# A change to a kernel

A Trainium2 kernel in raw Bass. Each change is traced through the code before it is run; then its result is given, and at the end why.

## The inputs

The reference program's inputs, by name, type and shape:

~~~text
x: float32 [50000, 128]
src: int32 [25000]
dst: int32 [25000]
edge_attr_16: float32 [25000, 16]
L0_gnn_W1: float32 [128, 256]
L0_gnn_b1: float32 [256]
L0_gnn_W2: float32 [256, 128]
L0_gnn_b2: float32 [128]
L1_gnn_w1l: float32 [128, 128]
L1_gnn_b1l: float32 [128]
L1_gnn_w1r: float32 [128, 128]
L1_gnn_w2l: float32 [128, 128]
L1_gnn_b2l: float32 [128]
L1_gnn_w2r: float32 [128, 128]
L2_gnn_lin_w: float32 [3, 128, 128]
L2_gnn_edge_w1: float32 [3, 16, 128]
L2_gnn_edge_b1: float32 [3, 128]
L2_gnn_edge_w2: float32 [3, 128, 128]
L2_gnn_edge_b2: float32 [3, 128]
L2_gnn_bias: float32 [3, 128]
L2_gnn_ln_w: float32 [3, 128]
L2_gnn_ln_b: float32 [3, 128]
L3_gnn_W_in: float32 [128, 128]
L3_gnn_a_src_in: float32 [2, 64]
L3_gnn_a_dst_in: float32 [2, 64]
L3_gnn_b_in: float32 [128]
L3_gnn_W_h: float32 [2, 128, 128]
L3_gnn_a_src_h: float32 [2, 2, 64]
L3_gnn_a_dst_h: float32 [2, 2, 64]
L3_gnn_b_h: float32 [2, 128]
L3_gnn_W_out: float32 [128, 128]
L3_gnn_a_src_out: float32 [2, 64]
L3_gnn_a_dst_out: float32 [2, 64]
L3_gnn_b_out: float32 [128]
~~~

## The kernel

This version passes the check below. Parts that the changes do not touch are left out, as marked.

~~~python
import concourse.bass as bass
from concourse import mybir
from contextlib import ExitStack
P = 128
N = 50000
E = 25000
D = 128
ED = 16
T = -(-E // P)
EP = T * P
QUADS = T // 4
QR = 4 * P
HALF = T // 2
NROW = EP + N
GW = D + 2
BIG = 1.0e30
FAR = 1.0e6
LN_EPS = 1e-5
PLAIN_QUADS = -(-N // QR)
PLAIN_TURNS = PLAIN_QUADS // 2
CARRY_ROW = {1: 0, 2: 32, 3: 64, 4: 96}
# ... lines 22 to 27 stand in the diff
class Steps:
    def __init__(self, sem, order, by=1, start=0, stages=KINDS, turns=QUADS):
        self.sem, self.order, self.by, self.start, self.stages, self.turns = sem, order, by, start, stages, turns
    def at(self, stage, turn, step=None):
        names = self.order.get(self.stages[stage], ())
        before = self.turns * sum(len(self.order.get(k, ())) for k in self.stages[:stage])
        k = 0 if step is None else names.index(step) + 1
        return turn * (self.by * len(names)) + (self.start + self.by * (before + k))
    def last(self, stage, turn, step):
        return self.at(stage, turn, step) - self.by * len(self.order[self.stages[stage]])
class Lagged:
    def __init__(self, sems, order, by=1):
        self.sems, self.order, self.by = sems, order, by
    def sem(self, q):
        return self.sems[q[2]]
    def at(self, q, step):
        m, c, _ = q
        k = self.by * len(self.order)
        return m * k + (c * k + self.by * (self.order.index(step) + 1))
# ... lines 47 to 52 left out
def gnn_program(nc, a, out):
    f32, i32, bf16 = mybir.dt.float32, mybir.dt.int32, mybir.dt.bfloat16
    ALU, ACT, AX = mybir.AluOpType, mybir.ActivationFunctionType, mybir.AxisListType
    ds = bass.ds
    ctx = ExitStack()
    with ctx:
        def sb(name, shape, dt=f32):
            return ctx.enter_context(nc.sbuf_tensor(name, shape, dt))
# ... lines 61 to 72 left out
        ident = sb("ident", [P, P])
        iota_row = sb("iota_row", [P, P])
        eps = sb("eps", [P, 1])
        ones_row, ones_bias = (sb(n, [P, P], bf16) for n in ("ones_row", "ones_bias"))
        w1 = sb("w1", [P, 256])
        w2 = sb("w2", [P, 2, D])
        b1 = sb("b1", [P, 2])
        w1l, w1r, w2l, w2r = (sb(n, [P, D]) for n in ("w1l", "w1r", "w2l", "w2r"))
        b1l = sb("b1l", [P, 1])
# ... lines 82 to 90 left out
        b2_r, b2l_r, lnw_r, lnb_r, gout_r, c2_r = (
            sb(n, [P, D]) for n in ("b2_r", "b2l_r", "lnw_r", "lnb_r", "gout_r", "c2_r"))
        bias_r = sb("bias_r", [P, D])
        rel, deg, wgcn, winv, wl2, dis2, te1, te2, te3, te4 = (
            sb(n, [P, T]) for n in ("rel", "deg", "wgcn", "winv", "wl2", "dis2", "te1", "te2", "te3", "te4"))
        idx_all, idx_l2, idx_dst, idx_x, idx_src = (
# ... lines 97 to 100 left out
        FI4 = sb("FI4", [HALF, 4, 2, P])
# ... lines 102 to 104 left out
        V = sb("V", [HALF, 6, 2, P])
        W4 = sb("W4", [HALF, 4, 2, P])
        HS = sb("HS", [HALF, 4, 2, P])
        ends = sb("ends", [HALF, 2, 12])
# ... lines 109 to 113 left out
        G = sb("G", [P, T, GW])
        NV = sb("NV", [P, 4, T])
        ES = sb("ES", [P, 2, T])
        PT = sb("PT", [P, 4, T])
        idx_slot = sb("idx_slot", [P, 8], i32)
        S = sb("S", [P, 8, P])
        LO = sb("LO", [P, 8, P])
        CR = sb("CR", [P, 2, GW])
# ... lines 122 to 127 stand in the diff
        M = XIN
        U = sb("U", [P, 4, D])
        GN = sb("GN", [P, 4, D])
        UT = sb("UT", [P, QR])
        OT = sb("OT", [P, QR])
        H1T = sb("H1T", [P, 2, QR])
        RO = sb("RO", [P, 4, GW])
        RB = sb("RB", [P, 4, D])
# ... lines 136 to 138 left out
        sd, rs, nb = (sb(n, [P, 4]) for n in ("sd", "rs", "nb"))
# ... lines 140 to 165 left out
        PNB = {k: [lend(11808 + 32 * k + 4 * b, 4) for b in (0, 1)] for k in (1, 2, 3)}
# ... lines 167 to 176 left out
        is_part = lend(2 * ROOM + 9200, 3)
        E8 = lend(2 * ROOM + 9300, 4, 8 * ED)
        node_val, node_src = (lend(2 * ROOM + 10000 + k * 2 * T, T, 2) for k in (0, 1))
# ... lines 180 to 185 stand in the diff
            return t.rearrange("p (j c) -> p j c", j=4)
        F_IN = {"F": [gated(S), gated(LO), gated(H1T), F4[:, :, :]],
                "FO": [gated(S), gated(LO), OWN[:, :, :], RO[:, :, :]]}
        F_HT = [UT, OT]
# ... lines 190 to 192 left out
        PS = ctx.enter_context(nc.psum_tensor("PS", [P, 8, 512], f32))
        def bank(b, w=D, k=4):
            return PS[:, b, 0:k * w].rearrange("p (j c) -> p j c", j=k)
        def sums_of(kind, h, j, w, rows=P):
# ... lines 197 to 207 left out
        def wide(v, n):
            return v.unsqueeze(2).to_broadcast([v.shape[0], v.shape[1], n])
        def on4(v):
            return v.unsqueeze(1).to_broadcast([P, 4, D])
# ... lines 212 to 221 left out
        p_ready = sem("p_ready")
        e_ld = sem("e_ld")
        e_split = Steps(sem("e_split"), {"E": ("high", "rest1", "mid", "rest2", "placed")}, 1, 0, ["E"], QUADS)
# ... lines 225 to 229 left out
        AGG = ("C1", "C2", "S1", "S2", "LA", "LB", "GA", "GZ")
        four = ("t3", "t2", "t1", "t0")
        def steps(name, order, by=1, start=0):
# ... lines 233 to 241 stand in the diff
        xin = steps("xin", {k: ("rows",) for k in ("C2", "S2", "LB", "GZ")}, 16)
        eas = steps("eas", {k: ("attr",) for k in ("LA", "LB")}, 16)
        st_t = steps("st_t", {k: ("table",) for k in KINDS if k != "GZ"}, 16)
        st_x = steps("st_x", {k: ("rows",) for k in ("X", "C2", "S1", "S2", "LB")}, 16)
# ... lines 246 to 265 stand in the diff
        vd2 = steps("vd2", {"LB": ("lnw", "lnb", "x", "stats", "aggr")})
        vd3 = steps("vd3", {"LB": ("rs", "nb")})
        ad2 = steps("ad2", {"LB": ("sd", "g")})
        BEHIND = {"S2": 2, "LB": 2}
# ... lines 270 to 274 left out
        m_v = Steps(sem("m_v"), {"mid": ("es", "max", "maxes", "own", "owns", "power", "weights")}, 1, 0, ["mid"], 0)
        m_a = Steps(sem("m_a"), {"mid": ("exp",)}, 1, 0, ["mid"], 0)
        def lagged(name, order, by=1):
            return Lagged([sem(f"{name}_{b}") for b in (0, 1)], order, by)
# ... lines 279 to 290 left out
        def beside(name, order, by=1, turns=PLAIN_QUADS):
# ... lines 292 to 306 left out
        LAST = QUADS - 1
# ... lines 308 to 315 left out
        def alone(eng, *waits):
            for _, value in waits:
                eng.compute_val(value)
            eng.wait_ge(c_pool, 13)
            for sm, value in waits:
                eng.wait_ge(sm, value)
        def ready(eng, *waits):
            waits = [(c.sem(q), c.at(q, step)) for c, q, step in waits if q is not None]
            if len(waits) == 1:
                eng.wait_ge(*waits[0])
            elif waits:
                alone(eng, *waits)
        LAGS = 3
        def plain_stage(eng, body):
            for i in range(6):
                body(i // 2, i % 2)
            with eng.Fori(3, PLAIN_TURNS - 1) as m:
                for b in (0, 1):
# ... lines 334 to 339 stand in the diff
        def by_fours(eng, body, ahead):
            whole = PLAIN_QUADS // 4
            for k in range(4):
                body(0, k)
# ... lines 344 to 396 left out
                dve.wait_ge(gat[j].sem, gat[j].at(s, LAST, "rows"))
# ... lines 398 to 460 left out
            pe.wait_ge(m_v.sem, m_v.at(0, mid, "own"))
# ... lines 462 to 482 left out
        def _(sp):
# ... lines 484 to 527 left out
                    sp.wait_ge(gat[j].sem, gat[j].at(0, m, "rows"))
# ... lines 529 to 565 left out
            def beside_gathers(s):
                ph = ATTENTION.index(s)
                kind = BESIDE[ph]
                def at(m, k):
                    if isinstance(m, int):
                        return min((4 * m + k) * QR, N - QR)
                    return m * (4 * QR) + k * QR
                def load(m, k):
                    if not isinstance(m, int) or m:
                        used, step = (f_t, "turn") if kind == "F" else (f_v, "sum")
# ... lines 576 to 579 left out
                def store(m, k):
                    if isinstance(m, int) and 4 * m + k == PLAIN_QUADS - 1:
                        sp.wait_ge(f_st[k - 1].sem, f_st[k - 1].at(ph, m, "rows"))
                    sp.wait_ge(f_v.sem, f_v.at(ph, quad_of(m, k), "rows" if kind == "F" else "sum"))
                    if kind == "F":
                        sp.dma_start(plain_rows(TAB[s + 1], at(m, k) + EP), F_OUT[k % 2][:, :, :]).then_inc(f_st[k].sem, 16)
                    else:
                        sp.dma_start(plain_rows(out, at(m, k)), F_SUM[k][:, :, :]).then_inc(f_st[k].sem, 16)
                def step(m, k):
                    here, behind = shifted(m, k, 0), shifted(m, k, 4)
# ... lines 590 to 596 left out
            for s, kind in STAGES[1:]:
# ... lines 598 to 604 left out
                def quad(n):
                    return LAST - n if isinstance(n, int) else n * (-1) + LAST
                def load_attr(n):
# ... lines 608 to 614 stand in the diff
                    sp.dma_start(OWNS[h][:, :, 0:w], quad_rows(OWN_SRC[s], quad(n))).then_inc(own[h].sem, 16)
                def load_x(n):
                    first = isinstance(n, int) and n == 0
                    used = vd2 if kind == "LB" and not first else vd
                    sp.wait_ge(used.sem, used.at(s, n) if first else used.last(s, n, "x"))
                    sp.dma_start(XIN[:, :, :], quad_rows(X_SRC[s], quad(n))).then_inc(xin.sem, 16)
                def store_x(n):
                    if kind in ("C2", "S2", "LB"):
                        made = vd2 if kind == "LB" else vd
                        sp.wait_ge(made.sem, made.at(s, n, "x"))
                        sp.dma_start(quad_rows(X_DST[s], quad(n)), RB[:, :, :]).then_inc(st_x.sem, 16)
                def store(n):
                    astep, rows = {"C2": ("g", GN[:, :, :]), "C1": ("rows", RO[:, :, 0:D]),
                                   "S1": ("rA", RO[:, :, 0:D]), "S2": ("rows", RO[:, :, 0:D]),
                                   "LA": ("rows", RO[:, :, 0:D]), "LB": ("rows", RO[:, :, :]),
                                   "GA": ("rows", RO[:, :, :])}[kind]
                    done = ad_t if kind in ad_t.order else ad
                    sp.wait_ge(done.sem, done.at(s, n, astep))
                    sp.dma_start(quad_rows(TAB[s + 1], quad(n)), rows).then_inc(st_t.sem, 16)
                    if kind == "S1":
                        sp.wait_ge(vd.sem, vd.at(s, n, "rB"))
                        sp.dma_start(quad_rows(X_DST[s], quad(n)), RB[:, :, :]).then_inc(st_x.sem, 16)
                if kind == "LB":
# ... lines 638 to 653 left out
                    for n in (LAST - 2, LAST - 1, LAST):
                        turn(n)
                    store_x(LAST)
# ... lines 657 to 667 stand in the diff
                        load_x(n + 1)
# ... lines 669 to 675 stand in the diff
                            store(k)
                if kind in eas.order:
# ... lines 678 to 806 left out
                    pool.wait_ge(own[b].sem, own[b].at(s, m, "rows"))
# ... lines 808 to 841 left out
        def _(dve):
            v = nc.vector
            count = [0]
            def link(ins):
                count[0] += 1
                ins.then_inc(p_dve, 1)
                dve.wait_ge(p_dve, count[0])
# ... lines 849 to 854 left out
            FI, A, last, cm0, lm1, lm0, lm = FI4[:, 0], A4[:, 0], V[:, 0], V[:, 1], V[:, 2], V[:, 3], V[:, 4]
# ... lines 856 to 895 left out
                last_ = v.scalar_tensor_tensor(W4[:, 3, b], LMB[:, b, :], cb[:, 1, b:b + 1], HS[:, 1, b],
                                               ALU.add, ALU.max)
# ... lines 898 to 905 stand in the diff
                for k in (0, 1):
                    link(v.tensor_tensor(avt, WX[:, l, 0:D], av[2 * l + k], ALU.mult))
                    link(v.tensor_reduce(WX[:, l, D + 2 * k:D + 2 * k + 2], avt.rearrange("p (h c) -> p h c", h=2),
                                         AX.X, ALU.add))
# ... lines 910 to 938 left out
            dve.wait_ge(p_p, 3)
            v.tensor_copy(deg[:, :], PS[:, 0, 0:T])
# ... lines 941 to 946 stand in the diff
            v.memset(relK[:, :], -1.0)
            link(v.tensor_scalar(keep[:, :], relL[:, :], 1.0, None, ALU.is_equal))
            def of_tile(t, j):
                return t.rearrange("p (q j) -> p j q", j=4)[:, j, :]
            for j in (3, 2, 1, 0):
                for i in range(j + 1, 5):
                    row = CARRY_ROW[i]
# ... lines 954 to 1012 left out
            def hidden(q):
                if q is None:
                    return
                ready(dve, (q_p[1], q, "h1b"))
                done(q, 1, v.tensor_scalar(PH1[:, 1, :], PS[:, 2, :], b1[:, 1:2], 0.0, ALU.add, ALU.max))
# ... lines 1018 to 1033 left out
            def rows(q, t):
                if q is None:
                    return
                ready(dve, (q_p[3], q, f"r{t}"), (q_st[f"t{t}"], earlier(q, 1), f"t{t}"))
                done(q, 3, v.tensor_copy(PR[t], pair(6)))
# ... lines 1039 to 1043 left out
                    dve.wait_ge(gat[j].sem, gat[j].at(0, m, "rows"))
# ... lines 1045 to 1057 left out
                dve.wait_ge(ad.sem, ad.at(0, turn_of(q), "sd"))
# ... lines 1059 to 1103 left out
            dve.wait_ge(p_a, 2)
            link(v.reciprocal(wgcn[:, :], te3[:, :]))
            link(v.reciprocal(te4[:, :], te4[:, :]))
# ... lines 1107 to 1112 stand in the diff
                weight = {"C": wgcn, "S": winv}.get(KINDS[s][0])
                dve.wait_ge(agg.sem, agg.at(s, n, "t0") - 2)
                if j == 3:
# ... lines 1116 to 1118 left out
                    firsts = FS[:, h, :].rearrange("p (i c) -> p i c", c=FIRSTS + 32)[:, :, 0]
# ... lines 1120 to 1136 left out
            def messages(s, n, h):
                dve.wait_ge(pd_e.sem, pd_e.at(s, n, "em"))
                for j in (3, 2, 1, 0):
                    dve.wait_ge(gat[j].sem, gat[j].at(s, n, "rows"))
                    t = n * (-4) + (4 * LAST + j)
                    row = G[:, ds(t, 1), 0:D]
                    v.scalar_tensor_tensor(row, row, wl2[:, ds(t, 1)], bank(5)[:, j:j + 1, :],
                                           ALU.mult, ALU.add).then_inc(mprod.sem, 1)
            def step(s, n, ins, name, *meanwhile):
# ... lines 1146 to 1148 left out
                alone(dve, (vd.sem, vd.at(s, n, name)))
            def sums(s, n, x_, k="", w1_=(), w2_=()):
# ... lines 1151 to 1155 left out
                i.then_inc(vd.sem, 1)
                for work in w2_:
                    work()
            def coef(s, n, k="", w1_=()):
# ... lines 1160 to 1165 stand in the diff
            def finish(s, kind, n, h, ahead, turn=0):
                Q4 = n * (-4) + 4 * LAST
                s3, s2, s1, s0 = ahead
                if kind in ONE_BANK:
# ... lines 1170 to 1189 stand in the diff
                    dve.wait_ge(ad.sem, ad.last(s, n, "g"))
# ... lines 1191 to 1205 stand in the diff
                    step(s, n, v.tensor_tensor(U4, A, own4, ALU.add), "comb", s3)
                    dve.wait_ge(xin.sem, xin.at(s, n, "rows"))
                    dve.wait_ge(st_x.sem, st_x.at(s, n))
                    dve.wait_ge(ad.sem, ad.last(s, n, "g"))
# ... lines 1210 to 1222 left out
                    dve.wait_ge(hself.sem, hself.at(s, n, "own"))
                    if kind == "GA":
                        dve.wait_ge(pd.sem, pd.last(s, n, "uT"))
                    step(s, n, v.tensor_tensor(U4, A, own4, ALU.add), "comb", s3)
# ... lines 1227 to 1236 left out
                        step(s, n, v.tensor_tensor(U[:, :, :], U[:, :, :], on4(gout_r[:, :]), ALU.add), "bias")
                        dve.wait_ge(xin.sem, xin.at(s, n, "rows"))
# ... lines 1239 to 1245 left out
            def finish_lb(s, n, h, ahead):
                s3, s2, s1, s0 = ahead
# ... lines 1248 to 1257 left out
                    dve.wait_ge(ad2.sem, ad2.at(s, n - 2, "sd"))
# ... lines 1259 to 1276 left out
                    dve.wait_ge(ad.sem, ad.at(s, n, "sd"))
# ... lines 1278 to 1283 left out
                    dve.wait_ge(xin.sem, xin.at(s, n - 1, "rows"))
# ... lines 1285 to 1299 left out
            def beside_gathers(s):
                ph = ATTENTION.index(s)
                kind = BESIDE[ph]
                def rows(m, k):
                    dve.wait_ge(f_r.sem, f_r.at(ph, quad_of(m, k), "rows"))
                    if not isinstance(m, int) or 4 * m + k > 1:
                        q, b = shifted(m, k, 2)
                        dve.wait_ge(f_st[b].sem, f_st[b].at(ph, q, "rows"))
                    v.tensor_copy(F_OUT[k % 2][:, :, :], pair(2 + 2 * (k % 2))).then_inc(f_v.sem, 1)
                def bias(m, k):
                    dve.wait_ge(f_x[k].sem, f_x[k].at(ph, m, "rows"))
                    v.tensor_tensor(F_X[k], F_X[k], on4(gout_r[:, :]), ALU.add).then_inc(f_v.sem, 1)
                def total(m, k):
                    dve.wait_ge(f_in[k].sem, f_in[k].at(ph, m, "rows"))
                    dve.wait_ge(f_v.sem, f_v.at(ph, quad_of(m, k), "bias"))
# ... lines 1315 to 1317 left out
                def step(m, k):
# ... lines 1319 to 1324 left out
            for s, kind in STAGES:
                if kind == "X":
                    continue
                if kind in ATTENDED:
                    beside_gathers(s)
# ... lines 1330 to 1335 stand in the diff
                    if kind == "LB":
                        finish_lb(s, n, h, ahead)
# ... lines 1338 to 1358 left out
        def _(pe):
# ... lines 1360 to 1362 left out
            def mm(o, l, r, start=True, stop=True):
                return nc.tensor.matmul(o, l, r, start=start, stop=stop)
# ... lines 1365 to 1371 left out
            for b in (0, 1):
                turn(PS[0:HALF, 5, b:b + 1], crow[0:1, HALF * b:HALF * b + HALF])
# ... lines 1374 to 1380 stand in the diff
                i = turn(PS[0:1, 5, HALF * b:HALF * b + HALF], V[:, 2, b, P - 1:P])
            i.then_inc(p_p, 1)
            pe.wait_ge(c_load, LOADED)
            pe.wait_ge(p_ready, 1)
            def turn4(o, rows):
                for j in range(4):
                    i = turn(o[:, P * j:P * j + P], rows[:, j, :])
                return i
            def rows4(o, hT, w):
                for j in range(4):
                    i = mm(o[:, j, :], hT[:, P * j:P * j + P], w)
                return i
# ... lines 1393 to 1404 left out
            def hidden(q, half):
                if q is None:
                    return
                ready(pe, (q_a[1], q, "gT"))
                mm(PS[:, 1 + half], w1[:, P * half:P * half + P], PT1[:, :]).then_inc(q_p[1].sem(q), 1)
# ... lines 1410 to 1435 left out
            def rows(q):
                if q is None:
                    return
                ready(pe, (q_a[3], q, "gT"), (q_v[3], earlier(q, 1), "r8"))
                rows4(pair(6), PT3, WX[:, 0, 0:GW]).then_inc(q_p[3].sem(q), 1)
# ... lines 1441 to 1444 left out
                alone(pe, (e_split.sem, e_split.at(0, turn_of(q), "placed")))
# ... lines 1446 to 1474 left out
            def tile(s, n, h, j, between=None):
# ... lines 1476 to 1481 left out
                        pe.wait_ge(mprod.sem, mprod.at(s, n, "t0"))
# ... lines 1483 to 1487 left out
                        pe.wait_ge(vd.sem, vd.at(s, n, "comb") - 2 * len(vd.order[kind]))
# ... lines 1489 to 1491 left out
                def rows_of(i):
                    if kind in ("LA", "LB"):
                        pe.wait_ge(mprod.sem, mprod.at(s, n, f"t{i}"))
                    elif kind not in ATTENDED:
                        pe.wait_ge(gat[i].sem, gat[i].at(s, n, "rows"))
                    return G[:, ds(n * (-4) + (4 * LAST + i), 1), 0:w].rearrange("p t c -> p (t c)")
                pe.wait_ge(sel.sem, sel.at(s, n, f"t{j}"))
                if j == 3:
# ... lines 1500 to 1502 left out
                    r.then_inc(rsum.sem, 1)
# ... lines 1504 to 1507 left out
            def carries(s, n, h):
# ... lines 1509 to 1511 left out
                pe.wait_ge(carry.sem, carry.at(s, n, "firsts"))
                for i in (3, 2, 1, 0):
                    closes = i == 0 or (i == 1 and kind not in ONE_BANK)
                    r = mm(sums_of(kind, h, i, w), LO[0:high, 4 * h + i, :], CR[0:high, h, 0:w], False, closes)
# ... lines 1516 to 1557 stand in the diff
                    pe.wait_ge(ad.sem, ad.at(s, n, "n"))
                    turn4(PS[:, 6], GN).then_inc(pd.sem, 1)
                elif kind == "GA":
                    for t in ahead:
                        t()
                    pe.wait_ge(vd.sem, vd.at(s, n, "norm"))
                    turn4(PS[:, 4], U).then_inc(pd.sem, 1)
# ... lines 1565 to 1570 stand in the diff
                    pe.wait_ge(done.sem, done.at(s, n, name))
                o, w = (bank(7), linw[:, s - 4, :]) if KINDS[s] == "LA" else (pair(6, GW + 2), WX[:, s - 7, :])
                i = mm(o[:, 3 - j, :], OT[:, P * (3 - j):P * (3 - j) + P], w)
                if j == 0:
                    i.then_inc(pd.sem, 1)
            def tail_turn(s, n):
# ... lines 1577 to 1580 left out
                turn4(PS[:, 6 if KINDS[s] == "LB" else 4], GN).then_inc(pd.sem, 1)
            def tail_rows(s, n):
                pe.wait_ge(ad_t.sem, ad_t.at(s, n, "gT"))
# ... lines 1584 to 1587 left out
            def beside_gathers(s):
# ... lines 1589 to 1592 left out
                    pe.wait_ge(f_in[k].sem, f_in[k].at(ph, m, "rows"))
# ... lines 1594 to 1596 left out
                def rows(m, k):
                    n = quad_of(m, k)
                    pe.wait_ge(f_a.sem, f_a.at(ph, n, "hT"))
                    if not isinstance(m, int) or 4 * m + k > 1:
                        pe.wait_ge(f_v.sem, f_v.at(ph, n - 2, "rows"))
                    rows4(pair(2 + 2 * (k % 2)), F_HT[k % 2], WX[:, ph + 1, 0:GW]).then_inc(f_r.sem, 1)
                def step(m, k):
                    here, behind = shifted(m, k, 0), shifted(m, k, 1)
# ... lines 1605 to 1609 left out
            for s, kind in STAGES:
                if kind == "X":
                    continue
# ... lines 1613 to 1621 stand in the diff
                    behind = BEHIND.get(kind, QUADS)
                    def next_carries():
                        if at < LAST:
# ... lines 1625 to 1674 left out
        def _(act):
            def f(o, i, fn, **kw):
                return nc.scalar.activation(o, i, fn, **kw)
# ... lines 1678 to 1705 left out
            def hidden(q):
                if q is None:
                    return
                ready(act, (q_p[1], q, "h1a"))
                f(PH1[:, 0, :], PS[:, 1, :], ACT.Relu, bias=b1[:, 0:1]).then_inc(q_a[1].sem(q), 1)
# ... lines 1711 to 1780 left out
            def weighted(s, n, *tiles):
                for j in tiles:
                    t = n * (-4) + (4 * LAST + j)
                    for h in (0, 1):
                        row = G[:, ds(t, 1), 64 * h:64 * h + 64].rearrange("p t c -> p (t c)")
                        f(row, row, ACT.Copy, scale=PT[:, h, ds(t, 1)])
                    f(G[:, ds(t, 1), D:GW].rearrange("p t c -> p (t c)"),
                      PT[:, 0:2, ds(t, 1)].rearrange("p h t -> p (t h)"), ACT.Copy).then_inc(mprod.sem, 1)
            def carried(s, n, h, *tiles):
                w = GW if KINDS[s] in ATTENDED else D
                kind = KINDS[s]
                for j in tiles:
                    if j == 3:
                        act.wait_ge(rsum.sem, rsum.at(s, n, "rows"))
                        f(CR[0:FIRSTS, h, 0:w], first_sums(kind, w), ACT.Copy).then_inc(carry.sem, 1)
                    if j == 0:
                        row = CARRY_ROW[4]
                        act.wait_ge(agg.sem, agg.at(s, n, "t0"))
# ... lines 1799 to 1834 stand in the diff
                    sqrts(s, n)
                    ahead(0)
                    if at > 1:
# ... lines 1838 to 1845 left out
                elif kind == "LA":
# ... lines 1847 to 1855 left out
                    f(OT[:, :], PS[:, 6, :], ACT.Relu, scale=lnw_c[:, l:l + 1],
                      bias=lnb_c[:, l:l + 1]).then_inc(ad_t.sem, 1)
# ... lines 1858 to 1882 left out
                elif kind == "GA":
# ... lines 1884 to 1886 left out
                    act.wait_ge(pd.sem, pd.at(s, n, "uT"))
                    f(OT[:, :], PS[:, 4, :], ACT.Relu, bias=gb_c[:, s - 8:s - 7]).then_inc(ad.sem, 1)
                else:
                    ahead(3, 2)
# ... lines 1891 to 1896 stand in the diff
                act.wait_ge(pd.sem, pd.at(s, n, "rows"))
                f(RO[:, :, :], pair(6), ACT.Copy).then_inc(done.sem, 1)
                f(NV[:, :, ds(Q4, 4)].rearrange("p k j -> p j k"), pair(6, GW + 2)[:, :, D:GW + 2],
                  ACT.Copy).then_inc(done.sem, 1)
            def tail_turned(s, n):
                act.wait_ge(pd.sem, pd.at(s, n, "gT"))
                f(OT[:, :], PS[:, 6 if KINDS[s] == "LB" else 4, :], ACT.Copy).then_inc(ad_t.sem, 1)
            def tail_out(s, n):
                if KINDS[s] in ("S2", "LA"):
                    act.wait_ge(st_t.sem, st_t.at(s, n))
                    act.wait_ge(pd.sem, pd.at(s, n, "rows"))
                    f(RO[:, :, 0:D], bank(7), ACT.Copy).then_inc(ad_t.sem, 1)
                else:
                    attention_rows(s, n, ad_t)
            def beside_gathers(s):
# ... lines 1912 to 1914 left out
                def turned(m, k):
                    act.wait_ge(f_t.sem, f_t.at(ph, quad_of(m, k), "turn"))
                    f(F_HT[k % 2][:, :], PS[:, k % 2, :], ACT.Relu, bias=gb_c[:, ph:ph + 1]).then_inc(f_a.sem, 1)
                by_fours(act, turned, 0)
            for s, kind in STAGES:
                if kind == "X":
                    continue
# ... lines 1922 to 1927 stand in the diff
                    def next_tiles(*tiles):
                        for j in tiles:
# ... lines 1930 to 1974 left out
~~~

## The check

Each version is built for the chip and then run in the instruction-level simulator with its race detector on. The run must end, and the outputs must be finite and agree with the reference within bounds. A version can fail by a data race, a semaphore race, a deadlock, NaN or inf, wrong values, a read of memory that it has not written, or a refusal by the build. The simulator fills memory that was never written with NaN and refuses most reads of bytes that still belong to an earlier tile.

## Change 1, to the kernel above

~~~diff
--- before.py
+++ after.py
@@ -22,6 +22,8 @@
 FIRSTS = CARRY_ROW[3] + 1
 BIAS = 32
 ONE_BANK = ('C1', 'C2', 'S1', 'S2', 'LA', 'LB')
+TURNED = ("C1", "S1")
+LEAD = 2
 ATTENDED = ("GA", "GZ")
 PARTS = [(w, e) for w in range(3) for e in range(3)][:8]
 KINDS = ["X", "C1", "C2", "S1", "S2", "LA", "LA", "LB", "GA", "GA", "GA", "GZ"]
@@ -122,6 +124,7 @@
         FS = sb("FS", [P, 2, 3 * FIRSTS + 96])
         relK = sb("relK", [P, T])
         keep = sb("keep", [1, T])
+        relB = sb("relB", [P, T])
         OWN = sb("OWN", [P, 4, GW])
         F4 = sb("F4", [P, 4, GW])
         XIN = sb("XIN", [P, 4, D])
@@ -180,6 +183,7 @@
         e_rest = lend(2 * ROOM + 9300 + 512, 2, 4 * ED)
         LBU = (U[:, :, :], OWN[:, :, 0:D])
         OWNS = (OWN, F4)
+        UTB = (UT[:, :], U[:, :, :].rearrange("p j c -> p (j c)"))
         def gated(t):
             return t[:, :, :].rearrange("p s c -> p (s c)")[:, 0:4 * GW].rearrange("p (j c) -> p j c", j=4)
         def rowwise(t):
@@ -233,9 +237,13 @@
             return Steps(sem(name), order, by, start)
         gat = [steps(f"gat{j}", {k: ("rows",) for k in KINDS}, 16) for j in range(4)]
         sel = steps("sel", {k: four for k in AGG})
-        rsum = steps("rsum", {k: ("rows",) for k in AGG})
+        rsum = steps("rsum", {k: ("rows",) for k in AGG if k not in TURNED})
         agg = steps("agg", {k: ("t0",) for k in AGG}, 1, 2)
-        carry = steps("carry", {k: ("firsts", "t0") for k in AGG})
+        carry = steps("carry", {k: ("firsts", "t0") for k in AGG if k not in TURNED})
+        summed = steps("summed", {k: four for k in TURNED})
+        scaled_own = steps("scaled_own", {"C1": ("own",)})
+        own_turned = steps("own_turned", {"S1": ("oT",)})
+        own_kept = steps("own_kept", {"S1": ("oT",)})
         mprod = steps("mprod", {"LA": four, "LB": four, "GA": ("quad",), "GZ": four}, 1, 4)
         own = [Steps(sem(f"own{b}"), {k: ("rows",) for k in ("C1", "C2", "S1", "S2", "GA", "GZ")}, 16, 0, KINDS,
                      (QUADS + 1 - b) // 2) for b in (0, 1)]
@@ -246,20 +254,20 @@
         st_o = [[sem(f"st_o{h}{j}") for j in range(4)] for h in (0, 1)]
         vd = steps("vd", {
             "X": ("stats", "aggr", "rs", "nb"),
-            "C1": ("own", "comb", "h1b"),
+            "C1": ("h1b",),
             "C2": ("own", "comb", "x", "stats", "aggr", "rs", "nb"),
-            "S1": ("comb", "rB"),
+            "S1": ("rB",),
             "S2": ("comb", "x", "stats", "aggr", "rs", "nb"),
             "LA": ("stats", "aggr", "rs", "nb"),
             "LB": ("stats", "aggr", "rs", "nb"),
             "GA": ("den", "comb", "dene", "rden", "norm"),
             "GZ": ("den", "comb", "dene", "rden", "norm", "bias", "x")})
         pd = steps("pd", {
-            "C1": ("uT", "h1a", "h1b", "rows"), "S1": ("oT", "uT", "hT", "rA", "rB"), "S2": ("gT", "rows"),
+            "C1": ("h1a", "h1b", "rows"), "S1": ("hT", "rA", "rB"), "S2": ("gT", "rows"),
             "LA": ("nT", "rows"), "LB": ("gT", "rows"), "GA": ("uT", "rows")}, 1, 4)
         ad = steps("ad", {
-            "X": ("sd", "g"), "C1": ("uT", "h1a", "rows"), "C2": ("sd", "g"),
-            "S1": ("oT", "uT", "hT", "rA"), "S2": ("sd", "g"),
+            "X": ("sd", "g"), "C1": ("h1a", "rows"), "C2": ("sd", "g"),
+            "S1": ("hT", "rA"), "S2": ("sd", "g"),
             "LA": ("sd", "n"), "LB": ("sd", "n"),
             "GA": ("uT", "rows", "nv")})
         ad_t = steps("ad_t", {"S2": ("gT", "rows"), "LB": ("gT", "rows", "nv"), "LA": ("nT", "rows")})
@@ -334,6 +342,16 @@
                     body(m, b)
             for i in range(2 * PLAIN_TURNS - 2, PLAIN_QUADS + LAGS):
                 body(i // 2, i % 2)
+        def by_quads(eng, body, ahead, behind=0):
+            for n in range(-ahead, 2):
+                body(n, n % 2, n // 2)
+            with eng.Fori(1, LAST // 2 - 1) as m:
+                for b in (0, 1):
+                    body(m * 2 + b, b, m)
+            for n in range(LAST - 2, LAST + 1 + behind):
+                body(n, n % 2, n // 2)
+        def among(n, by=0):
+            return not isinstance(n, int) or 0 <= n + by <= LAST
         def turn_of(q):
             m, c, _ = q
             return m + c if c else m
@@ -608,7 +626,7 @@
                     alone(sp, (pd_e.sem, pd_e.at(s, n) if isinstance(n, int) and n == 0 else pd_e.last(s, n, "rT")))
                     sp.dma_start(eat[:, :], EAT[:, ds(quad(n) * QR, QR)]).then_inc(eas.sem, 16)
                 def load_own(n, h):
-                    used, step = {"S1": (pd, "oT")}.get(kind, (vd, "comb"))
+                    used, step = {"S1": (own_turned, "oT"), "C1": (agg, "t0")}.get(kind, (vd, "comb"))
                     first = isinstance(n, int) and n < 2
                     sp.wait_ge(used.sem, used.at(s, 0) if first else used.at(s, n - 2, step))
                     w = GW if kind in ATTENDED else D
@@ -657,11 +675,13 @@
                     store(LAST - 1)
                     store(LAST)
                     continue
-                lag = {"S2": 2, "LA": 1, "GA": 1}.get(kind, 0)
+                lag = {"C1": 3, "S1": 1, "S2": 2, "LA": 1, "GA": 1}.get(kind, 0)
                 def turn(n, h):
-                    at = n if isinstance(n, int) else 2
+                    at = n if isinstance(n, int) else 3
                     if kind in eas.order and at < LAST - 2:
                         load_attr(n + 3)
+                    if kind == "C1" and at >= lag:
+                        store(n - lag)
                     if kind in own[h].order and at < LAST - 1:
                         load_own(n + 2, h)
                     if kind in xin.order and at < LAST:
@@ -669,7 +689,7 @@
                     store_x(n)
                     if kind == "GZ":
                         return
-                    if at >= lag:
+                    if kind != "C1" and at >= lag:
                         store(n - lag)
                     if at == LAST:
                         for k in range(LAST - lag + 1, LAST + 1):
@@ -898,8 +918,10 @@
             link(last_)
             v.scalar_tensor_tensor(V[:, 1], W4[:, 3], 1.0, W4[:, 2], ALU.add, ALU.subtract)
             link(v.tensor_tensor(V[:, 0], W4[:, 2], W4[:, 1], ALU.subtract))
-            v.tensor_scalar_max(V[:, 2], V[:, 0], 0.0)
+            link(v.tensor_scalar_max(V[:, 2], V[:, 0], 0.0))
+            link(v.scalar_tensor_tensor(ends[:, :, 9:10], V[:, 2, :, P - 1:P], 1.0, ends[:, :, 8:9], ALU.add, ALU.mult))
             v.tensor_copy(V[:, 3], dst2)
+            v.tensor_scalar_add(V[:, 5], ends[:, :, 9:10].to_broadcast([HALF, 2, P]), -1.0)
             v.tensor_copy(V[:, 4], srcraw[:, :, :]).then_inc(p_v, 1)
             dve.wait_ge(c_load, LOADED)
             for l in range(4):
@@ -941,6 +963,7 @@
             v.tensor_copy(rel[:, :], PS[:, 1, 0:T])
             v.tensor_copy(te3[:, :], PS[:, 3, 0:T])
             v.tensor_copy(idx_src[:, :], PS[:, 4, 0:T])
+            v.tensor_copy(relB[:, :], PS[:, 6, 0:T])
             v.tensor_copy(relL[:, :], PS[0:1, 5, 0:T])
             link(v.tensor_scalar(te2[:, :], PS[:, 2, 0:T], -FAR, FAR, ALU.mult, ALU.add))
             link(v.scalar_tensor_tensor(relL[:, :], relL[:, :], 1.0, cont[:, :], ALU.add, ALU.mult))
@@ -1107,6 +1130,8 @@
             link(v.tensor_tensor(wl2[:, :], te4[:, :], te2[:, :], ALU.mult))
             link(v.reciprocal(winv[:, :], deg[:, :]))
             link(v.reciprocal(dis2[:, :], dis2[:, :]))
+            link(v.tensor_copy(te3[:, :], idx_dst[:, :]))
+            link(v.scalar_tensor_tensor(dis2[:, :], te3[:, :], FAR / 2, dis2[:, :], ALU.is_lt, ALU.mult))
             v.memset(te4[:, 0:1], 0.0).then_inc(p_ready, 1)
             def select(s, n, h, j):
                 Q4 = n * (-4) + 4 * LAST
@@ -1160,6 +1185,46 @@
                 dve.wait_ge(ad.sem, ad.at(s, n, "sd" + k))
                 step(s, n, v.reciprocal(rs[:, :], sd[:, :]), "rs" + k, *w1_)
                 v.scalar_tensor_tensor(nb[:, :], mv[:, :, 0], -1.0, rs[:, :], ALU.mult, ALU.mult).then_inc(vd.sem, 1)
+            def select_turned(s, n, h, j):
+                Q4 = n * (-4) + 4 * LAST
+                weight = {"C1": wgcn, "S1": winv}[KINDS[s]]
+                dve.wait_ge(agg.sem, agg.at(s, n, "t0") - 2)
+                v.tensor_scalar(S[:, 4 * h + j, :], iota_row[:, :], rel[:, ds(Q4 + j, 1)], weight[:, ds(Q4 + j, 1)],
+                                ALU.is_equal, ALU.mult).then_inc(sel.sem, 1)
+            def carried_rows(n, h):
+                Q4 = n * (-4) + 4 * LAST
+                v.tensor_tensor(LO[:, 4 * h:4 * h + 4, :], iota_row[:, :].unsqueeze(1).to_broadcast([P, 4, P]),
+                                wide(relB[:, ds(Q4, 4)], P), ALU.is_equal)
+            def sums_turned(s, n, h, more):
+                dve.wait_ge(agg.sem, agg.at(s, n, "t0"))
+                for j in (3, 2, 1, 0):
+                    alone(dve, (summed.sem, summed.at(s, n) if j == 3 else summed.at(s, n, f"t{j + 1}")))
+                    from_ = UTB[1 - h][:, 0:1] if j == 3 else UTB[h][:, P * j + P:P * j + P + 1]
+                    v.scalar_tensor_tensor(UTB[h][:, P * j:P * j + P], LO[:, 4 * h + j, :], from_,
+                                           PS[:, 2 * h, P * j:P * j + P], ALU.mult, ALU.add).then_inc(summed.sem, 1)
+                    more(j)
+            def turned_stage(s, kind):
+                def body(n, h, m):
+                    def more(j):
+                        if among(n, 3):
+                            select_turned(s, n + 3, 1 - h, j)
+                    if among(n, 1):
+                        sums_turned(s, n + 1, 1 - h, more)
+                    if kind == "C1" and among(n):
+                        dve.wait_ge(pd.sem, pd.at(s, n, "h1b"))
+                        v.tensor_scalar(H1T[:, 1, :], PS[:, 6, :], b1[:, 1:2], 0.0, ALU.add,
+                                        ALU.max).then_inc(vd.sem, 1)
+                    if among(n, 3):
+                        carried_rows(n + 3, 1 - h)
+                    if kind == "S1" and among(n):
+                        dve.wait_ge(pd.sem, pd.at(s, n, "rB"))
+                        dve.wait_ge(st_x.sem, st_x.at(s, n))
+                        v.tensor_tensor(RB[:, :, :], bank(4), on4(b2l_r[:, :]), ALU.add).then_inc(vd.sem, 1)
+                for n in (0, 1):
+                    for j in (3, 2, 1, 0):
+                        select_turned(s, n, n, j)
+                    carried_rows(n, n)
+                by_quads(dve, body, 1)
             def aggregated(s, n):
                 dve.wait_ge(agg.sem, agg.at(s, n, "t0"))
                 dve.wait_ge(carry.sem, carry.at(s, n, "t0"))
@@ -1170,20 +1235,11 @@
                     A, U4, own4 = bank(2 * h), U[:, :, :], OWNS[h][:, :, 0:D]
                 else:
                     A, U4, own4 = all_sums(h), by_bank(U[:, :, :]), by_bank(OWNS[h][:, :, 0:D])
-                if kind in ("C1", "C2"):
+                if kind == "C2":
                     dve.wait_ge(own[h].sem, own[h].at(s, turn, "rows"))
                     ins = v.tensor_tensor(own4, own4, wide(dis2[:, ds(Q4, 4)], D), ALU.mult)
                     step(s, n, ins, "own")
-                    if kind == "C1":
-                        dve.wait_ge(pd.sem, pd.last(s, n, "uT"))
                     aggregated(s, n)
-                if kind == "C1":
-                    v.tensor_tensor(U4, A, own4, ALU.add).then_inc(vd.sem, 1)
-                    for work in (s3, s2, s1, s0):
-                        work()
-                    dve.wait_ge(pd.sem, pd.at(s, n, "h1b"))
-                    v.tensor_scalar(H1T[:, 1, :], PS[:, 6, :], b1[:, 1:2], 0.0, ALU.add, ALU.max).then_inc(vd.sem, 1)
-                elif kind == "C2":
                     step(s, n, v.tensor_tensor(U4, A, own4, ALU.add), "comb", s3)
                     dve.wait_ge(xin.sem, xin.at(s, n, "rows"))
                     dve.wait_ge(st_x.sem, st_x.at(s, n))
@@ -1191,15 +1247,6 @@
                     step(s, n, v.tensor_tensor(RB[:, :, :], U[:, :, :], XIN[:, :, :], ALU.add), "x", s2)
                     sums(s, n, RB, "", (s1,), (s0,))
                     coef(s, n)
-                elif kind == "S1":
-                    dve.wait_ge(pd.sem, pd.last(s, n, "uT"))
-                    aggregated(s, n)
-                    v.tensor_copy(U4, A).then_inc(vd.sem, 1)
-                    for work in (s3, s2, s1, s0):
-                        work()
-                    dve.wait_ge(pd.sem, pd.at(s, n, "rB"))
-                    dve.wait_ge(st_x.sem, st_x.at(s, n))
-                    v.tensor_tensor(RB[:, :, :], bank(4), on4(b2l_r[:, :]), ALU.add).then_inc(vd.sem, 1)
                 elif kind == "S2":
                     dve.wait_ge(own[h].sem, own[h].at(s, turn, "rows"))
                     aggregated(s, n)
@@ -1330,6 +1377,9 @@
                     attention_middle(dve, v, link, s)
                     if kind == "GZ":
                         dve.wait_ge(m_v.sem, m_v.at(0, ATTENTION.index(s), "weights"))
+                if kind in TURNED:
+                    turned_stage(s, kind)
+                    continue
                 def quad(n, h, s=s, kind=kind, turn=0):
                     more = not isinstance(n, int) or n < LAST - 1
                     ahead = [(lambda j=j: select(s, n + 2, h, j)) if more else (lambda: None) for j in (3, 2, 1, 0)]
@@ -1374,7 +1424,7 @@
                 i = turn(PS[0:HALF, 6, b:b + 1], brow[0:1, HALF * b + 1:HALF * b + HALF + 1])
             i.then_inc(p_p, 1)
             pe.wait_ge(p_v, 3)
-            for c, t in enumerate((V[:, 1], V[:, 2], FI4[:, 0], V[:, 3], V[:, 4])):
+            for c, t in ((0, V[:, 1]), (1, V[:, 2]), (2, FI4[:, 0]), (3, V[:, 3]), (4, V[:, 4]), (6, V[:, 5])):
                 for b in (0, 1):
                     turn(PS[:, c, HALF * b:HALF * b + HALF], t[:, b, :])
             for b in (0, 1):
@@ -1516,42 +1566,9 @@
                 r.then_inc(agg.sem, 1)
             def finish(s, kind, n, h, m, ahead):
                 t3, t2, t1, t0, carry4 = ahead
-                if kind == "C1":
-                    t3()
-                    pe.wait_ge(vd.sem, vd.at(s, n, "comb"))
-                    turn4(PS[:, 4], U).then_inc(pd.sem, 1)
-                    t2()
-                    t1()
-                    t0()
-                    pe.wait_ge(ad.sem, ad.at(s, n, "uT"))
-                    mm(PS[:, 5, :], w1[:, 0:P], UT[:, :]).then_inc(pd.sem, 1)
-                    mm(PS[:, 6, :], w1[:, P:2 * P], UT[:, :]).then_inc(pd.sem, 1)
-                    carry4()
-                    pe.wait_ge(ad.sem, ad.at(s, n, "h1a"))
-                    pe.wait_ge(vd.sem, vd.at(s, n, "h1b"))
-                    for j in range(4):
-                        for k in (0, 1):
-                            i = mm(bank(7)[:, j, :], H1T[:, k, P * j:P * j + P], w2[:, k, :], k == 0, k == 1)
-                    i.then_inc(pd.sem, 1)
-                elif kind == "C2":
+                if kind == "C2":
                     for t in ahead:
                         t()
-                elif kind == "S1":
-                    pe.wait_ge(own[h].sem, own[h].at(s, m, "rows"))
-                    turn4(PS[:, 5], OWNS[h][:, :, 0:D]).then_inc(pd.sem, 1)
-                    t3()
-                    pe.wait_ge(vd.sem, vd.at(s, n, "comb"))
-                    turn4(PS[:, 4], U).then_inc(pd.sem, 1)
-                    t2()
-                    t1()
-                    t0()
-                    pe.wait_ge(ad.sem, ad.at(s, n, "uT"))
-                    mm(PS[:, 6, :], w1l[:, :], UT[:, :], True, False)
-                    mm(PS[:, 6, :], w1r[:, :], OT[:, :], False, True).then_inc(pd.sem, 1)
-                    carry4()
-                    pe.wait_ge(ad.sem, ad.at(s, n, "hT"))
-                    rows4(bank(7), H1T[:, 0, :], w2l[:, :]).then_inc(pd.sem, 1)
-                    rows4(bank(4), H1T[:, 0, :], w2r[:, :]).then_inc(pd.sem, 1)
                 elif kind == "LA":
                     for t in ahead:
                         t()
@@ -1565,6 +1582,56 @@
                 else:
                     for t in ahead:
                         t()
+            def sums_turned(s, n, h, m):
+                def rows_of(j):
+                    return G[:, ds(n * (-4) + (4 * LAST + j), 1), 0:D].rearrange("p t c -> p (t c)")
+                for j in (3, 2, 1, 0):
+                    pe.wait_ge(sel.sem, sel.at(s, n, f"t{j}"))
+                    pe.wait_ge(gat[j].sem, gat[j].at(s, n, "rows"))
+                    i = mm(PS[:, 2 * h, P * j:P * j + P], rows_of(j), S[:, 4 * h + j, :], j == 3,
+                           KINDS[s] == "S1" and j == 0)
+                if KINDS[s] == "C1":
+                    pe.wait_ge(scaled_own.sem, scaled_own.at(s, n, "own"))
+                    for j in (3, 2, 1, 0):
+                        i = mm(PS[:, 2 * h, P * j:P * j + P], OWNS[h][:, j, 0:D], ident[:, :], False, j == 0)
+                i.then_inc(agg.sem, 1)
+            def turned_stage(s, kind):
+                def hidden(n, h):
+                    pe.wait_ge(summed.sem, summed.at(s, n, "t0"))
+                    if kind == "C1":
+                        mm(PS[:, 5, :], w1[:, 0:P], UTB[h]).then_inc(pd.sem, 1)
+                        mm(PS[:, 6, :], w1[:, P:2 * P], UTB[h]).then_inc(pd.sem, 1)
+                    else:
+                        mm(PS[:, 6, :], w1l[:, :], UTB[h], True, False)
+                        pe.wait_ge(own_kept.sem, own_kept.at(s, n, "oT"))
+                        mm(PS[:, 6, :], w1r[:, :], OT[:, :], False, True).then_inc(pd.sem, 1)
+                def own_turn(n, h, m):
+                    pe.wait_ge(own[h].sem, own[h].at(s, m, "rows"))
+                    turn4(PS[:, 5], OWNS[h][:, :, 0:D]).then_inc(own_turned.sem, 1)
+                def rows(n):
+                    if kind == "C1":
+                        pe.wait_ge(ad.sem, ad.at(s, n, "h1a"))
+                        pe.wait_ge(vd.sem, vd.at(s, n, "h1b"))
+                        for j in range(4):
+                            for k in (0, 1):
+                                i = mm(bank(7)[:, j, :], H1T[:, k, P * j:P * j + P], w2[:, k, :], k == 0, k == 1)
+                        i.then_inc(pd.sem, 1)
+                    else:
+                        pe.wait_ge(ad.sem, ad.at(s, n, "hT"))
+                        rows4(bank(7), H1T[:, 0, :], w2l[:, :]).then_inc(pd.sem, 1)
+                        pe.wait_ge(vd.sem, vd.at(s, n))
+                        rows4(bank(4), H1T[:, 0, :], w2r[:, :]).then_inc(pd.sem, 1)
+                def body(n, h, m):
+                    if among(n):
+                        hidden(n, h)
+                    if among(n, LEAD):
+                        sums_turned(s, n + LEAD, h, m + 1)
+                    if kind == "S1" and among(n, 1):
+                        own_turn(n + 1, 1 - h, m + h)
+                    if among(n):
+                        rows(n)
+                for n in range(-LEAD, QUADS):
+                    body(n, n % 2, n // 2)
             def late_rows(s, n, j):
                 if j == 3:
                     done, name = (ad_t, "nT") if KINDS[s] == "LA" else (ad, "uT")
@@ -1613,9 +1680,13 @@
                 pe.wait_ge(vd.sem, vd.at(s, 0))
                 pe.wait_ge(ad.sem, ad.at(s, 0))
                 pe.wait_ge(ad_t.sem, ad_t.at(s, 0))
+                pe.wait_ge(summed.sem, summed.at(s, 0))
                 if kind in ATTENDED:
                     beside_gathers(s)
                     attention_turns(pe, turn, s)
+                if kind in TURNED:
+                    turned_stage(s, kind)
+                    continue
                 def quad(n, h, m, s=s, kind=kind):
                     at = n if isinstance(n, int) else 2
                     edge = kind in ("LA", "LB")
@@ -1799,36 +1870,12 @@
                         f(CR[row:row + 1, 1 - h, 0:w], sums_of(kind, h, j, w, 1), ACT.Copy).then_inc(carry.sem, 1)
             def finish(s, kind, n, h, ahead):
                 late = not isinstance(n, int) or n > 0
-                def out_rows():
-                    act.wait_ge(st_t.sem, st_t.at(s, n))
-                    act.wait_ge(pd.sem, pd.at(s, n, "rA" if kind == "S1" else "rows"))
-                    f(RO[:, :, 0:D], bank(7), ACT.Copy).then_inc(ad.sem, 1)
                 if kind == "C2":
                     ahead(3, 2, 1)
                     sqrts(s, n)
                     ahead(0)
                     act.wait_ge(st_t.sem, st_t.at(s, n))
                     scaled(s, n, ACT.Relu)
-                elif kind == "C1":
-                    ahead(3)
-                    act.wait_ge(pd.sem, pd.at(s, n, "uT"))
-                    f(UT[:, :], PS[:, 4, :], ACT.Copy).then_inc(ad.sem, 1)
-                    ahead(2)
-                    act.wait_ge(pd.sem, pd.at(s, n, "h1a"))
-                    f(H1T[:, 0, :], PS[:, 5, :], ACT.Relu, bias=b1[:, 0:1]).then_inc(ad.sem, 1)
-                    ahead(1, 0)
-                    out_rows()
-                elif kind == "S1":
-                    act.wait_ge(pd.sem, pd.at(s, n, "oT"))
-                    f(OT[:, :], PS[:, 5, :], ACT.Copy).then_inc(ad.sem, 1)
-                    ahead(3)
-                    act.wait_ge(pd.sem, pd.at(s, n, "uT"))
-                    f(UT[:, :], PS[:, 4, :], ACT.Copy).then_inc(ad.sem, 1)
-                    ahead(2)
-                    act.wait_ge(pd.sem, pd.at(s, n, "hT"))
-                    f(H1T[:, 0, :], PS[:, 6, :], ACT.Relu, bias=b1l[:, 0:1]).then_inc(ad.sem, 1)
-                    ahead(1, 0)
-                    out_rows()
                 elif kind == "S2":
                     at = n if isinstance(n, int) else 2
                     ahead(3)
@@ -1891,6 +1938,40 @@
                     if not isinstance(n, int) or n < LAST - 1:
                         weighted(s, n + 2, 3, 2, 1, 0)
                     ahead(1, 0)
+            def turned_stage(s, kind):
+                def out_rows(n):
+                    act.wait_ge(st_t.sem, st_t.at(s, n))
+                    act.wait_ge(pd.sem, pd.at(s, n, "rA" if kind == "S1" else "rows"))
+                    f(RO[:, :, 0:D], bank(7), ACT.Copy).then_inc(ad.sem, 1)
+                def scale_own(n, h, m):
+                    Q4 = n * (-4) + 4 * LAST
+                    act.wait_ge(own[h].sem, own[h].at(s, m, "rows"))
+                    for j in range(4):
+                        row = OWNS[h][:, j, 0:D]
+                        i = f(row, row, ACT.Copy, scale=dis2[:, ds(Q4 + j, 1)])
+                    i.then_inc(scaled_own.sem, 1)
+                def body_c1(n, h, m):
+                    if among(n, -1):
+                        out_rows(n - 1)
+                    if among(n):
+                        act.wait_ge(pd.sem, pd.at(s, n, "h1a"))
+                        f(H1T[:, 0, :], PS[:, 5, :], ACT.Relu, bias=b1[:, 0:1]).then_inc(ad.sem, 1)
+                    if among(n, 3):
+                        scale_own(n + 3, 1 - h, m + 1 + h)
+                def body_s1(n, h, m):
+                    if among(n):
+                        act.wait_ge(pd.sem, pd.at(s, n, "hT"))
+                        f(H1T[:, 0, :], PS[:, 6, :], ACT.Relu, bias=b1l[:, 0:1]).then_inc(ad.sem, 1)
+                    if among(n, 1):
+                        act.wait_ge(own_turned.sem, own_turned.at(s, n + 1, "oT"))
+                        f(OT[:, :], PS[:, 5, :], ACT.Copy).then_inc(own_kept.sem, 1)
+                    if among(n):
+                        out_rows(n)
+                if kind == "C1":
+                    act.wait_ge(p_ready, 2)
+                    by_quads(act, body_c1, 3, 1)
+                else:
+                    by_quads(act, body_s1, 1)
             def attention_rows(s, n, done):
                 Q4 = n * (-4) + 4 * LAST
                 act.wait_ge(st_t.sem, st_t.at(s, n))
@@ -1922,6 +2003,9 @@
                 if kind in ATTENDED:
                     beside_gathers(s)
                     attention_exp(act, f, s)
+                if kind in TURNED:
+                    turned_stage(s, kind)
+                    continue
                 def quad(n, h, s=s, kind=kind):
                     at = n if isinstance(n, int) else 1
                     edge = kind in ("LA", "LB")
~~~

### Trace

1. Hunks in order:
- Constants `TURNED` and `LEAD = 2`.
- Buffer `relB` [P, T], 784 bytes per partition.
- `UTB` = (UT, U viewed flat).
- Semaphores: `rsum` and `carry` drop C1 and S1. `summed`, `scaled_own`, `own_turned`, `own_kept` are new.
- Step lists of `vd`, `pd`, `ad` for C1 and S1 are shortened.
- `by_quads` and `among` are new.
- SP: `load_own` waits on `agg` (C1) or `own_turned` (S1), store lag is 3 (C1) or 1 (S1), and symbolic `at` is 3.
- DVE prologue: `ends` column 9, `V[:, 5]`, `relB` from PSUM bank 6, and `dis2` masked through `te3`.
- DVE, PE and ACT: old C1/S1 branches go and `turned_stage` comes in, using banks 0/2, 4, 5, 6, 7 and tiles S, LO, UTB, OWNS, OT, H1T, RO, RB.

2. Loop bounds. T = 196, QUADS = 49, LAST = 48. `by_quads` runs its integer turns up to 1, then `Fori(1, 23)`, giving n = 2..45, then 46, 47, 48. With `ahead` 3, n = -3 has h = 1, m = -2, so `scale_own(n + 3, 1 - h, m + 1 + h)` is (0, 0, 0). n = -2 gives (1, 1, 0), and n = -1 gives (2, 0, 1). In the loop n + 3 is at most 48. `behind` 1 adds n = 49, which only does `out_rows(48)`. PE `own_turn` at n = -1, 0, 1 gives (0,0,0), (1,1,0), (2,0,1). All right.

3. Prologue. `V[:, 2]` is now linked before the `ends` line reads it, and that line is linked before `V[:, 5]` reads column 9. The `p_v` increment sits on a later DVE instruction. PE transposes `V[:, 5]` to bank 6 before the increment that gives `p_p` 3, and DVE copies `relB` after `dve.wait_ge(p_p, 3)`. Bank 6 was used before for `brow`, whose reader is in lines left out.

4. Is `act.wait_ge(p_ready, 2)` reachable? PE waits for `p_ready` 1 before its main work, while the printed increment on `te4` stands after the DVE definitions of the plain stage. That fits a first increment in left-out lines and `te4` as the second. The `te4` increment follows the linked masking of `dis2`, so ACT reads finished `dis2`.

5. PSUM groups. `sums_turned` starts with j = 3, `start` True, on bank 2h. j = 2, 1, 0 write other columns of the same bank without start, so they overwrite where bits are clear; the Trainium skill's PSUM page gives this as a working idiom. C1 then adds `OWNS` times `ident` onto set bits. Bank 2h is rewritten for n + 2 only after `hidden(n)` waited on `summed` t0 of n, so DVE has read it. Closed.

6. Reuse of UTB. DVE writes UTB[1-h] for n + 1 after `agg(n + 1)`. PE issues that in body n - 1 after `hidden(n - 1)`, and matmuls complete in program order per the TensorE page. The last reader of that buffer is finished.

7. C1 hidden layer. Bank 5/6 writes for n follow `rows(n - 1)`, which waited on h1a and h1b of n - 1. H1T[:, 0] is written after ACT's `out_rows(n - 1)` waited on pd "rows". Bank 7 for n waits on h1a(n), issued after `out_rows(n - 1)`. The ad count is 2n + 1 at h1a and 2n + 2 at rows, matching ACT order. Closed.

8. S1. Bank 5 for n + 1 follows `hidden(n)`, which waited on `own_kept(n)`. OT for n + 1 follows hT(n). Bank 4 waits on `vd.at(s, n)`, the end of rB(n - 1). Closed.

9. SP cycle in C1: turn N does `store(N - 3)`, then `load_own(N + 2)`, which needs agg(N). ACT does `scale_own(N)` in body N - 3, before `out_rows(N - 3)` in body N - 2. No cycle follows. With lag 3, the first symbolic turn must be at least 3; the loop bounds are left out, so this stays open.

10. S slots. `select_turned(n + 3)` waits for `agg` of n + 1, the last reader of that half. The prologue selects wait for values already owed by earlier stages. Closed.

11. Does the DVE read of LO follow its write by a completed wait? `carried_rows` writes LO with no increment. In the loop, LO for n + 3 is written in body n and read in body n + 2. Body n + 1 lies between, and its `alone(dve, (summed...))` waits meet increments of later DVE instructions, so that case closes.

12. The first trip differs. The prologue order is select(0) t3..t0, `carried_rows(0)`, select(1) t3..t0, `carried_rows(1)`, then `sums_turned(0)`. Its first waits are `agg(0)`, which needs only sel of quad 0 (raised before `carried_rows(0)`), and `summed.at(s, 0)`, a total from before this stage. Neither follows the write of LO[:, 0:4, :]. The j = 3 read of `LO[:, 3, :]` therefore rests on issue order alone. The j = 2 read waits on `summed` t3 and is covered.

13. Does issue order suffice? The VectorE page says a same-engine read-after-write is not made safe by the DRAIN. It also reports that one intervening op removed staleness in its measurements, and here five intervene. The surrounding code puts `link`, `step` or a wait on `f_v` before printed dependent reads, so a detector built on semaphores would report this pair. The S1 prologue repeats it.

14. First carry. For n = 0, j = 3, `from_` is `UTB[1][:, 0:1]`, column 0 of U, multiplied by LO, which is zero there if `relB` is -1. Zero times NaN is NaN. C1 used to write U with "comb" before reading it; no printed line before C1 writes U. Left-out preparation lines may, so this is possible only. In S1, U holds C2 values.

15. First own loads in C1. They now wait on `agg.at(s, 0)`, which is 2, instead of the end of X on `vd`. A use of OWN or F4 in X is not printed, so no failure follows. Operand rules: `from_` is a [P, 1] scalar, only one tensor input lies in PSUM, and GpSimd touches none. Legal.

16. Weighing. The steady state holds together. The weakest printed place is the unordered LO write and its j = 3 read in the prologue, present on every schedule if the detector asks for semaphores on one engine. Next are the unprinted origin of U's first column and the store lag. The forecast is a data race, with a pass still quite possible.

Verdict before the run: it fails with a data race (chance of passing: 42 in 100).

### Result

The version failed with a data race.

~~~text
RaceCondition: Single-core race (core 0)
READ(LO) without proper synchronization with prior op WRITE(LO) which is DVE instruction #4520, but this READ is only synchronized with DVE instructions through #4519.
Prior Instruction I-15394 : DVE TensorTensor out=[dt.float32@LO_set:[[1024, 128], [1, 512]]] in=[dt.float32@iota_row_set:[[128, 128], [0, 4], [1, 128]], dt.float32@relB_set+192:[[196, 128], [1, 4], [0, 128]]] op=AluOpType.is_equal 
Current Instruction I-15407 : DVE TensorScalarPtr wait:S[summed]>=0 out=[dt.float32@UT_set+384:[[512, 128], [1, 128]]] in=[dt.float32@LO_set+384:[[1024, 128], [1, 128]], dt.float32@U_set:[[512, 128], [1, 1]], dt.float32@PS_set+384:[[4096, 128], [1, 128]]] op0=AluOpType.mult reverse0=False op1=AluOpType.add reverse1=False apply_transpose=False is_tensor_scalar_addr=False is_scalar_tensor_tensor=True is_tensor_tensor_scan=False negate_second_output=False  update:S[summed]++1
~~~

## Trying a fix

Step 12 found it: #4520 is `carried_rows(0, 0)`, #4519 the t0 select behind `agg(0)`, and I-15407 the j = 3 read, whose `summed` wait is for 0. The write must precede the t0 select yet follow the slot wait; both turned stages share this prologue.

~~~diff
--- before.py
+++ after.py
@@ -1223,6 +1223,7 @@
                 for n in (0, 1):
                     for j in (3, 2, 1, 0):
+                        if j == 0:
+                            carried_rows(n, n)
                         select_turned(s, n, n, j)
-                    carried_rows(n, n)
                 by_quads(dve, body, 1)
             def aggregated(s, n):
~~~

The write of `LO` now stands before the t0 select, whose `sel` increment PE counts before raising `agg(0)`, so the DVE wait on `agg(0)` covers it, as the message shows for #4519. No count or space changes, and three selects with their `agg` waits still come first. The main risk is the one of step 14: column 0 of `U` may be unwritten at the first C1 read, and zero times NaN stays NaN. Chance of passing: 57 in 100.

The patched version failed with a data race.

~~~text
RaceCondition: Single-core race (core 0)
WRITE(LO) without proper synchronization with prior op READ(LO) which is DVE instruction #4532, but this WRITE is only synchronized with DVE instructions through #4530.
Prior Instruction I-15422 : DVE TensorScalarPtr wait:S[summed]>=3 out=[dt.float32@UT_set:[[512, 128], [1, 128]]] in=[dt.float32@LO_set:[[1024, 128], [1, 128]], dt.float32@UT_set+128:[[512, 128], [1, 1]], dt.float32@PS_set:[[4096, 128], [1, 128]]] op0=AluOpType.mult reverse0=False op1=AluOpType.add reverse1=False apply_transpose=False is_tensor_scalar_addr=False is_scalar_tensor_tensor=True is_tensor_tensor_scan=False negate_second_output=False  update:S[summed]++1
[cut]
~~~

### A second try, on top of the first

The first race is gone; the patch fell short of a second one on `LO` that it had hidden. #4532 is the j = 0 read of `sums_turned` for quad 0: its wait is `summed` >= 3, and its slot is 0. DVE knows its own work through #4530, the j = 1 sum; #4531 is the select between. The message is cut before the current instruction, but the next printed write of `LO` slots 0 to 3 is `carried_rows(n + 3, 1 - h)` at n = -1. No wait on `summed` t0 stands between. The same gap opens every turn, in C1 and S1 alike, so the wait belongs before that call in the body. Step 14 is mended too: quad 0 multiplies column 0 of `U` by zero; column 0 of `iota_row`, already read by DVE, is a finite stand-in.

~~~diff
--- before.py
+++ after.py
@@ -1200,5 +1200,6 @@
                 for j in (3, 2, 1, 0):
                     alone(dve, (summed.sem, summed.at(s, n) if j == 3 else summed.at(s, n, f"t{j + 1}")))
-                    from_ = UTB[1 - h][:, 0:1] if j == 3 else UTB[h][:, P * j + P:P * j + P + 1]
+                    over = iota_row[:, 0:1] if isinstance(n, int) and n == 0 else UTB[1 - h][:, 0:1]
+                    from_ = over if j == 3 else UTB[h][:, P * j + P:P * j + P + 1]
                     v.scalar_tensor_tensor(UTB[h][:, P * j:P * j + P], LO[:, 4 * h + j, :], from_,
                                            PS[:, 2 * h, P * j:P * j + P], ALU.mult, ALU.add).then_inc(summed.sem, 1)
@@ -1216,4 +1217,5 @@
                                         ALU.max).then_inc(vd.sem, 1)
                     if among(n, 3):
+                        alone(dve, (summed.sem, summed.at(s, n + 1, "t0")))
                         carried_rows(n + 3, 1 - h)
                     if kind == "S1" and among(n):
~~~

The new wait counts the increment of the j = 0 sum, so every read of the four `LO` slots completes before they are rewritten. DVE raised that count earlier in its own stream, so no cycle arises, and n + 1 lies in range wherever the call runs. The first carry no longer depends on `U`. What remains is the store lag in the symbolic turns of SP, left-out bounds, and races that the stopped run never reached. Chance of passing: 66 in 100.

The patched version passed the check.

The run confirms that both `LO` races are gone for the check; the version was not run on a chip. Each cure is a real order, serving C1 and S1. The `iota_row` hunk guesses at left-out lines, and no run tested it alone. The first try's "must precede the t0 select" is too strong: an increment on the write with a wait before the read would serve.

## Why change 1 failed

The checker's messages set two rules: a DVE read needs a completed wait or an explicit drain that covers the earlier DVE write, and a DVE write needs one that covers the earlier DVE read of the same bytes. Before the change PE read `LO` in `carries`; in C1 and S1 DVE now both writes and reads it.

The Trainium skill's VectorE page denies that the DRAIN orders a read-after-write, but one intervening op removed the measured staleness; five stand here.

On a chip. Only the checker objects to this; by the code and the pages no harm to the result on a chip follows (not run).

The trace in hindsight. Step 12 decided the first fault and names its pair and half; step 13's count of five intervening operations recounts correctly.

One false phrase: step 12, "needs only sel of quad 0". `sums_turned` on PE also waits on `gat` and, in C1, on `scaled_own`; neither covers the `LO` write.

Step 11 tested only the read after the write. `carried_rows(n + 3)` also overwrites the half that `sums_turned(n + 1)` has just read, and the second run showed that the checker objects to that. Step 16's "The steady state holds together" is therefore false: this gap opens in the loop as well.

Steps 3, 4, 9, 14 and 15 rested partly on left-out lines. The patched version leaves the store lag as it was, so under the check that doubt closes. It replaces the first read of `U`.

To carry over. When a change makes DVE both write and read a scratch buffer, check two pairs: for each read, the first trip's included, that an explicit drain stands between or some wait before it can be met only once that write or a later DVE compute instruction has completed, directly or through another engine, because a steady-state wait can be trivially met on the first trip; and for each overwrite, that a completed wait or an explicit drain covers the last read before it.
